# A change to a kernel

A Trainium2 kernel in raw Bass. Each change is traced through the code before it is run; then its result is given, and at the end why.

## The inputs

From the reference program:

~~~python
kernel_name = 'mk_metaformer_d4_conv_nhwc256_r4_afb31f'
~~~

The reference program's inputs, by name, type and shape:

~~~text
x: float32 [16, 16, 16, 64]
L0_conv_w1: float32 [64]
L0_conv_b1: float32 [1]
L0_conv_w2: float32 [64]
L0_conv_b2: float32 [1]
L0_conv_w3: float32 [64]
L0_conv_b3: float32 [1]
L0_ffn_attention_mask: float32 [8, 1, 1, 1024]
L0_ffn_wr: float32 [64, 1]
L0_ffn_br: float32 [1]
L0_ffn_w1: float32 [64, 256]
L0_ffn_b1: float32 [256]
L0_ffn_w2: float32 [256, 64]
L0_ffn_b2: float32 [64]
L1_conv_om_kernel: float32 [3, 3, 64, 27]
L1_conv_om_bias: float32 [27]
L1_conv_kernel: float32 [576, 64]
L1_conv_bias: float32 [64]
L1_ffn_gate_w: float32 [64, 8]
L1_ffn_gate_b: float32 [8]
L1_ffn_W1: float32 [8, 64, 128]
L1_ffn_b1: float32 [8, 128]
L1_ffn_W2: float32 [8, 128, 64]
L1_ffn_b2: float32 [8, 64]
L2_conv_W: float32 [64, 64]
L2_ffn_router_w: float32 [8, 64]
L2_ffn_w1: float32 [8, 64, 64]
L2_ffn_b1: float32 [8, 64]
L2_ffn_w2: float32 [8, 64, 64]
L2_ffn_b2: float32 [8, 64]
L3_conv_w: float32 [64, 64, 3, 3]
L3_conv_b: float32 [64]
L3_conv_u1: complex64 [64, 1, 1, 1]
L3_conv_u2: complex64 [1, 64, 1, 1]
L3_conv_u3: complex64 [1, 1, 3, 1]
L3_ffn_Wr: float32 [64, 8]
L3_ffn_br: float32 [8]
L3_ffn_ln_g: float32 [8, 64]
L3_ffn_ln_b: float32 [8, 64]
L3_ffn_W1: float32 [8, 64, 256]
L3_ffn_b1: float32 [8, 256]
L3_ffn_W2: float32 [8, 256, 64]
L3_ffn_b2: float32 [8, 64]
~~~

## The kernel

This version passes the check below. Parts that the changes do not touch are left out, as marked.

~~~python
from contextlib import ExitStack
import concourse.bass as bass
from concourse import mybir
F32 = mybir.dt.float32
F32R = mybir.dt.float32r
BF16 = mybir.dt.bfloat16
I32 = mybir.dt.int32
ALU = mybir.AluOpType
ACT = mybir.ActivationFunctionType
AX = mybir.AxisListType
P = 128
C = 64
IMG = 16
NT = 4
BLK = NT * P
PIX = IMG * IMG
E = 8
NB = 8
TAPS = 9
KEEP = PIX // 2 - 1
PARTS = 3
HALF = IMG // 2
QUAD = 32
EPS_C, EPS_T = 1e-6, 1e-5
EPS_OF = [EPS_C, EPS_T, EPS_C, EPS_T, EPS_C, EPS_T, EPS_C, EPS_T]
PADDED = (2, 6)
SPLIT0 = {0: 0, 1: 8, 2: 16, 3: 24, 5: 32, 6: 40, 7: 48}
MOE = {3: 8, 5: 4, 7: 16}
CHUNK0 = {1: 0, 3: 16, 5: 80, 7: 112}
MOE0 = {3: 0, 5: 8, 7: 16}
PAIRS = E // 2
# ... lines 32 to 34 left out
SPLITS = {2: 2, 3: 16, 7: 20}
CREDIT = 2
PAIR_CREDIT = 4
def units_of(s):
    if s == 5:
        return [(c,) for c in range(MOE[s])]
    return [(c, c + 1) for c in range(0, MOE[s], 2)]
def weight_of(s, c):
    if s != 7:
        return c
    j, r = c // 4, c % 4
    return 2 * (2 * j + r % 2) + r // 2
def pair_of(s, c):
    return {3: c // 2, 5: c, 7: c // 4}[s]
def metaformer(nc, a, out):
    ctx = ExitStack()
    with ctx:
        def sb(name, shape, dt=F32):
            return ctx.enter_context(nc.sbuf_tensor(name, shape, dt))
        def sem(name):
            return ctx.enter_context(nc.semaphore(name))
        banks = ctx.enter_context(nc.psum_tensor("banks", [P, 8, 512], F32))
        bank = [banks[:, i, :] for i in range(8)]
        X = sb("X", [P, NB * NT, C])
        V = [sb(f"V{u}", [P, NT, C]) for u in range(2)]
        XN = sb("XN", [P, NT, C])
        VT = [sb(f"VT{u}", [C, BLK]) for u in range(2)]
        VS = [sb(f"VS{u}", [P, BLK], F32R) for u in range(2)]
# ... lines 63 to 72 left out
        VP = [sb(f"VP{u}", [P, 2, IMG + 2, IMG + 2], F32R) for u in range(2)]
# ... lines 74 to 85 left out
        before = sb("before", [P, 2, PIX])
# ... lines 87 to 125 left out
        XV = sb("XV", [P, NT, C])
        tmp = sb("tmp", [P, NT, C])
        cwide_rows = sb("cwide", [P, PAIRS * BLK])
        OMK = view(cwide_rows, 1536, (TAPS, 3 * TAPS))
# ... lines 130 to 134 left out
        KC = sb("KC", [P, TAPS, C])
# ... lines 136 to 142 left out
        HB = [sb(f"HB{u}", [P, NT * TAPS, P], BF16) for u in range(2)]
        HT = sb("HT", [P, 2, 2, BLK], BF16)
        XR = sb("XR", [P, 3, BLK])
        S = view(scratch, 0, (3, 2, BLK))
        Z = [view(region, u * NT * TAPS * C, (NT, TAPS * C)) for u in range(2)]
# ... lines 148 to 179 left out
        VM = [sb(f"VM{u}", [P, PIX]) for u in range(2)]
# ... lines 181 to 199 left out
        U = sb("U", [C, 3, TAPS + 1])
# ... lines 201 to 244 left out
        omt_psum = sem("omt_psum")
        omt_ready = sem("omt_ready")
        yt_ready = sem("yt_ready")
        y_turned = sem("y_turned")
# ... lines 249 to 284 left out
        ht_psum = sem("ht_psum")
        ht_ready = sem("ht_ready")
        xr_psum = sem("xr_psum")
        xr_ready = sem("xr_ready")
# ... lines 289 to 305 left out
        def row(ap):
            return ap.rearrange("(o n) -> o n", o=1)
        def col(ap):
            return ap.rearrange("(n o) -> n o", o=1)
        def bcast(ap, n):
            return row(ap).to_broadcast([n, ap.shape[0]])
# ... lines 312 to 357 left out
        def trips(eng, s, body):
            with eng.Fori(0, NB // 2 - 1) as i:
                body(i, s, s, 0)
            body(NB // 2 - 1, s, s + 1, NB)
        ctx.enter_context(nc.allow_non_contiguous_dma(reason="small vectors onto partitions"))
        block = ctx.enter_context(nc.Block())
        def pair(p):
            return banks[:, 2 + 2 * p:4 + 2 * p, :]
        def turned_hats(j):
            return bank[7][:, j * BLK // 2:(j + 1) * BLK // 2].bitcast(BF16)
        def inside(u, j, h):
            return VP[u][j * C:(j + 1) * C, :, 1 + h * IMG // 2:1 + (h + 1) * IMG // 2, 1:IMG + 1]
# ... lines 370 to 390 left out
            def link(ins):
                steps[0] += 1
                ins.then_inc(pool_step, 1)
                pool.wait_ge(pool_step, steps[0])
# ... lines 395 to 431 left out
            def add(out, x, y):
                link(pool.tensor_tensor(out, x, y, ALU.add))
            def sub(out, x, y):
                link(pool.tensor_tensor(out, x, y, ALU.subtract))
            def mul(out, x, y):
                link(pool.tensor_tensor(out, x, y, ALU.mult))
            def sum3(out, v):
                part = [v[:, :, j] if len(v.shape) == 3 else v[:, :, :, j] for j in range(3)]
                add(out, part[0], part[1])
                add(out, out, part[2])
            def over(v, n, axis):
                w = v.rearrange("p (o h w) -> p o h w", o=1, h=1) if axis == 0 else v.rearrange("p (o h w) -> p o h w", o=1, w=1)
                return w.to_broadcast([P, n, 3, 3])
            mhw = Mm[:].rearrange("p r (h w) -> p r h w", h=3)
            cp4 = cp[:].rearrange("p a r (h w) -> p a r h w", h=3)
            def products(v, axis):
                for r2 in range(2):
                    ins = pool.tensor_tensor(cp4[:, :, r2], mhw, over(v[:, r2], 2, axis), ALU.mult)
                link(ins)
            def d_step():
                products(vc, 1)
                sub(cs[:, 0], cp[:, 1, 0], cp[:, 0, 1])
                add(cs[:, 1], cp[:, 0, 0], cp[:, 1, 1])
                sum3(dc[:, 0], cs[:].rearrange("p r (h w) -> p r w h", h=3))
# ... lines 456 to 475 left out
            def times_q(t):
                for r2 in range(2):
                    ins = pool.tensor_tensor(cp[0:C, r2], t[:, r2:r2 + 1, 0:TAPS].to_broadcast([C, 2, TAPS]), qv[0:C], ALU.mult)
                link(ins)
            def sum9(out):
                v = cs[0:C].rearrange("p r (h w) -> p r h w", h=3)
                add(cs3[0:C], v[:, :, :, 0], v[:, :, :, 1])
                add(cs3[0:C], cs3[0:C], v[:, :, :, 2])
                add(out[:], cs3[0:C, :, 0], cs3[0:C, :, 1])
                add(out[:], out[:], cs3[0:C, :, 2])
            def squares(count):
                mul(sqv[:, 0:count], dc[:, 0:count], dc[:, 0:count])
                add(sq3[:, 0:count], sqv[:, 0:count, 0], sqv[:, 0:count, 1])
                sum3(nsq[:, 0:count], sq3[:, 0:count])
# ... lines 490 to 516 left out
            def rewind():
                pool.sem_clear(pool_step)
                steps[0] = 0
            def sigma_start():
                pool.wait_ge(sigma_loaded, 16 * len(sigma_loads))
                link(pool.tensor_scalar(vb[:, 1:2], vb[:, 1:2], -1.0, None, ALU.mult))
                link(pool.tensor_copy(vc[:], ubc[:].rearrange("p h r -> p r h")))
                pool.nop().then_inc(ch_req, 1)
            def sigma_matrix():
                pool.wait_ge(ch_act, 2)
                link(pool.tensor_copy(Mm[:].rearrange("p r k -> p (r k)"), msum[:, 0:2 * TAPS]))
                rewind()
            def sigma():
                d_step()
                squares(1)
                link(pool.tensor_tensor(nrm[:, 0:1], nsq[:, 0:1], half[:, 0:1], ALU.pow))
                link(pool.tensor_scalar(scl[:, 0:1], nrm[:, 0:1], 1e-12, None, ALU.add))
                link(pool.tensor_tensor(scl[:, 1:2], nsq[:, 0:1], minus1[:, 0:1], ALU.pow))
                pool.tensor_tensor(invsig[:], scl[:, 0:1], scl[:, 1:2], ALU.mult).then_inc(sig_ready, 1)
            def prep(b, s):
                if s == 8:
                    return
                pool.wait_ge(var_ready, b + (NB * s + 1))
                pool.tensor_tensor(rstd[:], vareps[:], neghalf[:], ALU.pow).then_inc(rstd_ready, 1)
            def prep_token(b, s):
                if s == 7:
                    pool.wait_ge(var2_ready, b + 1)
                    pool.tensor_tensor(rstd[:], vareps[:], neghalf[:], ALU.pow).then_inc(rstd2_ready, 1)
            def powers(m, s):
                pool.wait_ge(lg_ready, m + 1)
                if s == 3:
                    pool.tensor_tensor(ex[:].rearrange("p t e -> p (t e)"), euler[:],
                                       lg[:].rearrange("p t e -> p (t e)"), ALU.pow).then_inc(ex_ready, 1)
                else:
                    pool.tensor_tensor(ex2[:], euler[:, 0:NT], m2[:], ALU.pow).then_inc(ex_ready, 1)
# ... lines 552 to 585 left out
            def split(hi, raw, lo, first=None):
                link(pool.tensor_copy(hi, raw))
                pool.tensor_tensor(lo, raw, (first or hi).bitcast(F32), ALU.subtract).then_inc(split_ready, 1)
# ... lines 589 to 612 left out
                    powers(MOE0[s], s)
                prep(1, s)
                prep_token(1, s)
                if s == 0:
                    front()
                    rewind()
                if s == 1:
                    pool.wait_ge(w_loaded, 16 * len(loads))
                    split(KC_hi[:], KC[:].rearrange("p k f -> p (k f)"), KC_lo[:])
                    split(OMK_cols[:, :, 0, 0:3 * TAPS], OMK, OMK_cols[:, :, 1, 0:3 * TAPS])
                    rewind()
                if s == 6:
                    sigma()
                    rewind()
                trips(pool, s, body)
        @block.scalar
        def _(act):
            def copy_turned(dst, ready):
                for h in range(2):
                    ins = act.activation(dst.rearrange("c (m h n) -> c m h n", m=2, h=2)[:, :, h, :],
                                         bank[6][h * C:(h + 1) * C, 0:2 * P].rearrange("c (m n) -> c m n", m=2), ACT.Copy)
                ins.then_inc(ready, 1)
            def copy_padded(u, ready):
                for h in range(2):
                    ins = act.activation(inside(u, 0, h), bank[6][h * C:(h + 1) * C, 0:2 * P].rearrange("c (m y x) -> c m y x", m=2, x=IMG),
                                         ACT.Copy)
                ins.then_inc(ready, 1)
            def pad(b, s, u):
                act.wait_ge(vt_ready, b + (NB * s + 1))
                act.activation(VP[u][:, :, 1:IMG + 1, 1:IMG + 1],
                               VS[u][:].rearrange("c (m y x) -> c m y x", m=2, y=IMG), ACT.Copy).then_inc(vp_ready, 1)
            def prep_router(b, s, u):
                act.wait_ge(v_turned, b + (NB * s + 1 + CREDIT))
                if s == 4:
                    act.activation(VM[u][:], bank[6][:, 0:PIX], ACT.Copy).then_inc(vt_ready, 1)
                if s == 7:
                    copy_turned(VT[u][:], vt_ready)
            def prep(b, s, u, padded=True, routed=False):
                if not routed:
                    prep_router(b, s, u)
                if s == 7:
                    act.wait_ge(xn_turned, b + 1)
                if s == 6:
                    copy_padded(u, hi_ready)
                elif s in SPLIT0:
                    copy_turned(VS[u][0:C], hi_ready)
                if s == 2 and padded:
                    pad(b, s, u)
            def taps_of(at, v):
                n = (TAPS + 1 - v) // 2
                return at[v * C:(v + 1) * C, 256:256 + 2 * n].rearrange("p (j r) -> p r j", r=2)
            def places(t, v):
                return t.rearrange("p r (j v) -> p r j v", v=2)[:, :, 0:(TAPS + 1 - v) // 2, v]
            def slot1(n, at):
                act.wait_ge(ch_pe, n * 3 + 3)
                for v in range(2):
                    ins = act.activation(places(T1[:], v), taps_of(at, v), ACT.Copy)
                ins.then_inc(ch_act, 1)
            def slot2(n, at):
                act.wait_ge(ch_pe, n * 3 + 4)
                for v in range(2):
                    act.activation(places(U[:, 0:1, :], v), taps_of(at, v)[:, 1:2, :], ACT.Copy, scale=-1.0)
                for v in range(2):
                    ins = act.activation(places(U[:, 1:3, :], v), taps_of(at, v), ACT.Copy)
                ins.then_inc(ch_act, 1)
            def slot3(n, at):
                act.wait_ge(ch_pe, n * 3 + 5)
                act.activation(msum[:], at[:, 280:280 + 2 * TAPS + 4], ACT.Copy).then_inc(ch_act, 1)
            def prep_ahead(i, u, s, s_next, wrap):
                if u == 0 and s_next < 8:
                    prep(i * 2 + 2 - wrap, s_next, 0)
                elif u == 1 and not wrap:
                    prep(i * 2 + 3, s, 1)
            def gate_stage(i, s, s_next, wrap):
                for u in range(2):
                    b = i * 2 + u
                    act.wait_ge(a_bias, b + 1)
                    for t in range(NT):
                        ins = act.activation(Ex[:, t, :], bank[2 * u][:, (t // 2) * PIX:(t // 2 + 1) * PIX], ACT.Exp,
                                             bias=ebias[:, t:t + 1], scale=x1[:, t:t + 1],
                                             accum_out=den[:, t:t + 1])
                    ins.then_inc(a_exp, 1)
                    (slot1 if u == 0 else slot3)(i + STEP0[s], bank[7])
                    act.wait_ge(a_feat, b + 1)
                    act.activation(egate[:], feats[:], ACT.Exp, scale=-1.0).then_inc(a_gate, 1)
                    if u == 0:
                        slot2(i + STEP0[s], bank[7])
                    prep_ahead(i, u, s, s_next, wrap)
            def hidden(i, u, s, c, func, bias):
                per = 2 if s == 1 else MOE[s]
                n = i * (2 * per) + (CHUNK0[s] + u * per + c)
                act.wait_ge(h_psum, n + 1)
                act.wait_ge(l2_done, n + 1)
                slot = (u * per + c) % 4
                act.activation(hid[:, slot, :], bank[c % 2][:, :], func, bias=bias).then_inc(h_ready, 1)
            def topk_stage(i, s, s_next, wrap):
                for u in range(2):
                    b = i * 2 + u
                    for c in range(2):
                        hidden(i, u, s, c, ACT.Gelu_apprx_tanh, b1b[:, c:c + 1])
                    act.wait_ge(b_ranked, i * 2 + (u + 1))
                    for t in range(NT):
                        ins = act.activation(Sg[:, t, :], wrow[:, (t // 2) * PIX:(t // 2 + 1) * PIX], ACT.Sign,
                                             bias=wneg[:, t:t + 1], accum_out=signs[u][:, t:t + 1])
                    ins.then_inc(b_signs, 1)
                    (slot1 if u == 0 else slot3)(i + STEP0[s], bank[7])
                    act.wait_ge(l2_done, i * 4 + (2 * u + 2 + 4))
                    act.wait_ge(pair_turned, b + 1)
                    act.activation(ct[:], bank[5][:, :], ACT.Identity, bias=b2b[:]).then_inc(pair_copied, 1)
                    if u == 0:
                        slot2(i + STEP0[s], bank[7])
                    prep_ahead(i, u, s, s_next, wrap)
            def offsets_out(b):
                act.wait_ge(omt_psum, b + 1)
                act.activation(omt[:], bank[7][0:2 * QUAD, :], ACT.Identity, bias=omb[:]).then_inc(omt_ready, 1)
            def hats_start(b):
                act.wait_ge(om_ready, b + 1)
                om = bank[7][:, 0:P].rearrange("p (t f) -> p t f", t=NT)
                act.activation(offs[:], om[:, :, 0:2 * TAPS], ACT.Copy)
                act.activation(emask[:], om[:, :, 2 * TAPS:3 * TAPS], ACT.Exp, scale=-1.0).then_inc(emask_ready, 1)
            def hats_abs(b):
                flat = hats[:].rearrange("p a n g -> p (a n g)")
                act.wait_ge(dist_ready, b + 1)
                act.activation(flat, flat, ACT.Abs).then_inc(dist_abs, 1)
            def hats_relu(b):
                flat = hats[:].rearrange("p a n g -> p (a n g)")
                act.wait_ge(dist_abs, b + 1)
                act.activation(flat, flat, ACT.Relu, bias=1.0, scale=-1.0).then_inc(hat_made, 1)
            def hats_part(g, v, q):
                act.wait_ge(hat_ready, g + (q + 1))
                act.activation(HB[v][:].rearrange("p n (a r) -> p a n r", a=4)[:, :, :, HALF * q:HALF * (q + 1)],
                               (hats if q == 0 else rest)[:], ACT.Copy).then_inc(hb_ready, 1)
            def z_out(g, v, t, p):
                act.wait_ge(z_psum, g + 1)
                act.activation(Z[v][:, t, :].rearrange("p (h n) -> p h n", h=2),
                               pair(p)[:, :, 0:TAPS * C // 2], ACT.Copy).then_inc(z_copied, 1)
            def ht_out(g, slot, taps):
                act.wait_ge(ht_psum, g + 1)
                act.activation(HT[:, slot, 0:taps, :].rearrange("r k n -> r (k n)"),
                               bank[7][:, 0:taps * BLK // 2].bitcast(BF16), ACT.Copy).then_inc(ht_ready, 1)
            def xr_out(n, k):
                act.wait_ge(xr_psum, n + 1)
                act.wait_ge(s_ready, n + 1)
                act.activation(XR[:, k % 3, :], bank[0][:, :], ACT.Copy).then_inc(xr_ready, 1)
            def deform_start(s):
                for u in range(2):
                    gaps = HB[u][:].rearrange("p n (a r) -> p (n a) r", a=4)[:, :, PARTS * HALF:]
                    act.activation(gaps, ones[:, 0:1].rearrange("p (n o) -> p n o", o=1).to_broadcast([P, 4 * NT * TAPS, QUAD - PARTS * HALF]),
                                   ACT.Copy, scale=0.0)
                offsets_out(0)
                z_out(0, 0, 0, 0)
                hats_start(0)
                z_out(1, 0, 1, 1)
                hats_abs(0)
                hats_relu(0)
                prep(1, s, 1)
                for t in range(2, NT):
                    z_out(t, 0, t, t % 2)
                hats_part(0, 0, 0)
                hats_part(0, 0, 1)
                ht_out(0, 0, 2)
                xr_out(0, 0)
                ht_out(1, 1, 2)
                xr_out(1, 1)
                offsets_out(1)
            def deform_stage(i, s, s_next, wrap):
                for u in range(2):
                    b = i * 2 + u
                    v = 1 - u
                    more = u == 0 or not wrap
                    n = i * (2 * TAPS) + u * TAPS
                    g = i * 10 + 5 * u
                    z = i * (2 * NT) + (u + 1) * NT
                    hb = i * 4 + 2 * (u + 1)
                    if more:
                        hats_start(b + 1)
                    xr_out(n + 2, 2)
                    if more:
                        z_out(z, v, 0, v)
                        hats_abs(b + 1)
                    ht_out(g + 2, (5 * u + 2) % 2, 2)
                    xr_out(n + 3, 3)
                    slot1(b + STEP0[s], bank[6])
                    if more:
                        hats_relu(b + 1)
                    ht_out(g + 3, (5 * u + 3) % 2, 2)
                    xr_out(n + 4, 4)
                    if more:
                        z_out(z + 1, v, 1, v)
                    if u == 0:
                        prep(i * 2 + 2 - wrap, s_next, 0, padded=False)
                    elif not wrap:
                        prep(i * 2 + 3, s, 1, padded=False)
                    xr_out(n + 5, 5)
                    if more:
                        hats_part(hb, v, 0)
                    ht_out(g + 4, (5 * u + 4) % 2, 1)
                    xr_out(n + 6, 6)
                    if more:
                        z_out(z + 2, v, 2, v)
                        hats_part(hb, v, 1)
                    xr_out(n + 7, 7)
                    slot2(b + STEP0[s], bank[6])
                    if not wrap:
                        pad(b + 2, s, u)
                    xr_out(n + 8, 8)
                    if more:
                        ht_out(g + 5, (5 * u + 5) % 2, 2)
                        z_out(z + 3, v, 3, v)
                    slot3(b + STEP0[s], bank[6])
                    if more:
                        xr_out(n + 9, 9)
                        ht_out(g + 6, (5 * u + 6) % 2, 2)
                        xr_out(n + 10, 10)
                    if not wrap:
                        offsets_out(b + 2)
            def gelus(i, u, s, unit):
                per = MOE[s]
                for c in unit:
                    n = i * (2 * per) + (CHUNK0[s] + u * per + c)
                    w = weight_of(s, c)
                    act.wait_ge(h_psum, n + 1)
                    act.wait_ge(l2_done, n + 1)
                    act.activation(hid[:, c % 4, :], bank[c % 2][:, :], ACT.Gelu, bias=b1[s][:, w:w + 1]).then_inc(h_ready, 1)
            def cw_out(m):
                act.wait_ge(cw_turned, m + 1)
                act.activation(cwT[:], bank[4][0:2 * E, :], ACT.Copy).then_inc(cwt_ready, 1)
            def wide_out(p, j):
                act.wait_ge(wide_psum, p + 1)
                act.wait_ge(pair_used, p + 1)
                act.activation(cwide[:, j, :], bank[4][:, :], ACT.Copy).then_inc(wide_copied, 1)
            def expert_start(s):
                if s == 7:
                    act.wait_ge(set_vec, 4)
                gelus(0, 0, s, units_of(s)[0])
                cw_out(MOE0[s])
                prep(1, s, 1)
            def expert_stage(i, s, s_next, wrap):
                units = units_of(s)
                for u in range(2):
                    m = i * 2 + (MOE0[s] + u)
                    p = i * (2 * PAIRS) + (PAIR0[s] + u * PAIRS)
                    more = u == 0 or not wrap
                    for q, unit in enumerate(units):
                        j = pair_of(s, unit[0])
                        if q == 0 or pair_of(s, units[q - 1][0]) != j:
                            wide_out(p + j, j)
                        if q + 1 < len(units):
                            gelus(i, u, s, units[q + 1])
                        if s in STEP0 and q == 0:
                            (slot1 if u == 0 else slot3)(i + STEP0[s], bank[6])
                        if s in STEP0 and u == 0 and q == 2:
                            slot2(i + STEP0[s], bank[6])
                        if s == 7 and more and not (wrap and u == 0) and q == 5:
                            prep_router(i * 2 + (u + 2), s, u)
                    if u == 0 and s_next < 8:
                        prep(i * 2 + 2 - wrap, s_next, 0, routed=(s == 7))
                    elif u == 1 and not wrap:
                        prep(i * 2 + 3, s, 1, routed=(s == 7))
                    if more:
                        cw_out(m + 1)
                        gelus(i, u + 1, s, units[0])
            def similarities(m, u):
                for j in range(2):
                    act.wait_ge(e_psum, m + (j + 1))
                    act.activation(relu[u][:, j, :], bank[2 * u + j][:, :], ACT.Relu).then_inc(relu_ready, 1)
                act.wait_ge(relu_ready, m + 2)
                act.activation(sim[u].rearrange("p m n -> p (m n)"), relu[u].rearrange("p m n -> p (m n)"),
                               ACT.Square).then_inc(sim_ready, 1)
            def attention_stage(i, s, s_next, wrap):
                for u in range(2):
                    if u == 0 or not wrap:
                        similarities(i * 4 + 2 * (u + 1), 1 - u)
                    act.wait_ge(ya_psum, i * 2 + (u + 1))
                    act.activation(ya[:], bank[4 + u][:, 0:PIX], ACT.Copy).then_inc(ya_ready, 1)
                    prep_ahead(i, u, s, s_next, wrap)
            def conv_stage(i, s, s_next, wrap):
                for u in range(2):
                    prep_ahead(i, u, s, s_next, wrap)
            act.preload_act_table(ACT.Exp)
            for dst, src in sigma_loads:
                act.dma_start(dst, src).then_inc(sigma_loaded, 16)
            for dst, src in gate_loads[C]:
                act.dma_start(dst, src).then_inc(gate_loaded, 16)
            prep(0, 0, 0)
            act.wait_ge(ko_loaded, 16)
            slot2(-1, bank[5])
            act.wait_ge(ch_pe, 2)
            act.activation(msum[:, 0:2 * TAPS], bank[5][:, 280:280 + 2 * TAPS], ACT.Copy).then_inc(ch_act, 1)
            act.activation(Ko_taps[:], Ko[:].rearrange("o i k -> o k i"), ACT.Copy).then_inc(set_act, 1)
            prep(1, 0, 1)
            trips(act, 0, gate_stage)
            act.preload_act_table(ACT.Gelu_apprx_tanh)
            prep(1, 1, 1)
            trips(act, 1, topk_stage)
            act.preload_act_table(ACT.Exp)
            deform_start(2)
            trips(act, 2, deform_stage)
            act.preload_act_table(ACT.Gelu)
            for s, stage in enumerate((expert_stage, attention_stage, expert_stage, conv_stage, expert_stage), 3):
                if s in MOE:
                    expert_start(s)
                else:
                    prep(1, s, 1)
                if s == 4:
                    similarities(0, 0)
                trips(act, s, stage)
        @block.tensor
        def _(pe):
            pe.sem_inc(v_turned, CREDIT)
            pe.sem_inc(l2_done, 4)
            pe.sem_inc(pair_turned, 1)
            pe.sem_inc(s_used, 3)
            pe.wait_ge(consts_ready, 1)
            pe.wait_ge(ko_loaded, 16)
            for k in range(TAPS):
                ins = pe.transpose(bank[k // 8][0:C, (k % 8) * C:(k % 8 + 1) * C], Ko[:, :, k], ident[0:C, 0:C])
            ins.then_inc(set_pe, 1)
            def turned_weights():
                pe.transpose(bank[5][0:C, 0:E], wgrow[:], ident[0:E, 0:E])
                for j in range(2):
                    ins = pe.transpose(bank[5][0:C, E * (j + 1):E * (j + 2)], lng[:, j, :], ident[0:E, 0:E])
                ins.then_inc(set_pe, 1)
            def last_bias():
                pe.wait_ge(set_vec, 3)
# ... lines 938 to 951 left out
            def contract(vec, at):
                m = at[:, 280:280 + 2 * TAPS].rearrange("p (r k) -> p r k", r=2)
                pe.matmul(m, vec[:, 0:1].to_broadcast([C, P]), U[:, 0:2, 0:TAPS], start=True, stop=False)
                pe.matmul(m, vec[:, 1:2].to_broadcast([C, P]), U[:, 1:3, 0:TAPS], start=False, stop=True).then_inc(ch_pe, 1)
            def slot1(n, at, part=None):
                if part != 1:
                    pe.wait_ge(ch_req, n * 3 + 1)
                    pe.matmul(at[:, 276:277], ones[0:C, 0:P], ones[0:C, 0:1], start=True, stop=True)
                times(Ko_taps, va, at, part)
            def slot2(n, at, part=None):
                if part != 1:
                    pe.wait_ge(ch_act, n * 3 + 3)
                    pe.wait_ge(ch_req, n * 3 + 2)
                    pe.matmul(at[:, 298:300], ones[0:C, 0:P], bsq[:], start=True, stop=True)
                times(Ki, vb, at, part)
            def slot3(n, at):
                pe.wait_ge(ch_act, n * 3 + 4)
                pe.wait_ge(ch_req, n * 3 + 3)
                pe.matmul(at[:, 300:302], ones[0:C, 0:P], asq[:], start=True, stop=True)
                contract(au, at)
            def sigma_start():
                pe.wait_ge(set_vec, 1)
                pe.wait_ge(ch_req, 1)
                times(Ki, vb, bank[5])
                pe.wait_ge(ch_act, 1)
                pe.wait_ge(sigma_loaded, 16 * len(sigma_loads))
                contract(va, bank[5])
            def turn_v(b, s, u):
                if s or not isinstance(b, int) or b:
                    pe.wait_ge(vt_ready, b + NB * s)
                if s == 7 and (not isinstance(b, int) or b):
                    pe.wait_ge(xt_ready, b)
                pe.wait_ge(v_ready, b + (NB * s + 1))
                for m in range(2):
                    ins = pe.transpose(bank[6][:, m * P:(m + 1) * P], V[u][:, 2 * m:2 * m + 2, :].rearrange("p t c -> p (t c)"),
                                       ident[:])
                ins.then_inc(v_turned, 1)
            def turn_xn(b, s, u):
                if s == 7:
                    pe.wait_ge(xn_ready, b + 1)
                    pe.wait_ge(vt_ready, b + (NB * s + 1))
                    for m in range(2):
                        ins = pe.transpose(bank[6][:, m * P:(m + 1) * P], XN[:, 2 * m:2 * m + 2, :].rearrange("p t c -> p (t c)"),
                                           ident[:])
                    ins.then_inc(xn_turned, 1)
            def prep(b, s, u):
                turn_v(b, s, u)
                turn_xn(b, s, u)
            def prep_ahead(part, i, u, s, s_next, wrap):
                if u == 0 and s_next < 8:
                    part(i * 2 + 2 - wrap, s_next, 0)
                elif u == 1 and not wrap:
                    part(i * 2 + 3, s, 1)
            def exact(out, hi, lo, u):
                pe.matmul(out, hi, VS[u][:], start=True, stop=False)
                return pe.matmul(out, lo, VS[u][:], start=False, stop=True)
            def tokens(u, t):
                return VS[u][:, t * P:(t + 1) * P].bitcast(F32)
            def gate_rows(u):
                for j in range(2):
                    exact(bank[2 * u + j][:, :], rep_hi[:, j, :], rep_lo[:, j, :], u)
            def gate_cols(u):
                for t in range(NT):
                    ins = pe.matmul(bank[4 + u][:, t:t + 1], tokens(u, t), gcol[:, 1:2], start=True, stop=True)
                ins.then_inc(a_rows, 1)
            def gate_start(s):
                pe.wait_ge(vt_ready, 1)
                gate_rows(0)
                pe.wait_ge(gate_loaded, 16 * (len(gate_loads[0]) + len(gate_loads[C])))
                gate_cols(0)
                prep(1, s, 1)
                pe.wait_ge(set_act, 1)
                pe.wait_ge(ch_act, 2)
            def gate_stage(i, s, s_next, wrap):
                for u in range(2):
                    b = i * 2 + u
                    (slot1 if u == 0 else slot3)(i + STEP0[s], bank[7])
                    if u == 0 or not wrap:
                        pe.wait_ge(vt_ready, b + 2)
                        pe.wait_ge(block_done, b + 2)
                        gate_rows(1 - u)
                        gate_cols(1 - u)
                    if u == 0:
                        slot2(i + STEP0[s], bank[7])
                    prep_ahead(prep, i, u, s, s_next, wrap)
            def topk_stage(i, s, s_next, wrap):
                for u in range(2):
                    b = i * 2 + u
                    pe.wait_ge(vt_ready, b + (NB * s + 1))
                    pe.wait_ge(block_done, b + (NB * s + 1))
                    exact(bank[2 + u][:, :], rep_hi[:, 2, :], rep_lo[:, 2, :], u).then_inc(b_row, 1)
                    for c in range(2):
                        pe.wait_ge(h_ready, i * 4 + (2 * u + c + 1))
                        exact(bank[c][:, :], W1_hi[1][:, c, :], W1_lo[1][:, c, :], u).then_inc(h_psum, 1)
                    (slot1 if u == 0 else slot3)(i + STEP0[s], bank[7])
                    pe.wait_ge(h_ready, i * 4 + (2 * u + 2 + CREDIT))
                    for c in range(2):
                        pe.matmul(bank[5][c * C:(c + 1) * C, :], W2b[:, c, :], hid[:, 2 * u + c, :],
                                  start=True, stop=True, skip_group_check=True).then_inc(l2_done, 1)
                    pe.wait_ge(pair_copied, b + 1)
                    pe.wait_ge(block_done, b + (NB * s + CREDIT))
                    for t in range(NT):
                        ins = pe.matmul(bank[4][:, t * C:(t + 1) * C], ct[:, t * P:(t + 1) * P], fold[:],
                                        start=True, stop=True)
                    ins.then_inc(pair_turned, 1)
                    if u == 0:
                        slot2(i + STEP0[s], bank[7])
                    if u == 1 and wrap:
                        pe.wait_ge(ch_act, i * 3 + (3 * STEP0[s] + 5))
                    prep_ahead(prep, i, u, s, s_next, wrap)
            def window(u, m, k):
                return VP[u][:, m, k // 3:k // 3 + IMG, k % 3:k % 3 + IMG]
            def offsets(v):
                om = bank[7][0:2 * QUAD, :]
                for k in range(TAPS):
                    ins = pe.matmul(om, OMK_cols[:, k, :, :].rearrange("p j f -> p (j f)"), window(v, slice(0, 2), k),
                                    start=(k == 0), stop=(k == TAPS - 1))
                ins.then_inc(omt_psum, 1)
            def turn_offsets():
                for t in range(NT):
                    ins = pe.matmul(bank[7][:, QUAD * t:QUAD * (t + 1)], omt[:, t * P:(t + 1) * P], fold_quads[:],
                                    start=True, stop=True)
                ins.then_inc(om_ready, 1)
            def turn_output(dst):
                for h in range(2):
                    ins = pe.transpose(dst.rearrange("p (m h c) -> p h m c", m=2, h=2)[:, h], yt[:, h * P:(h + 1) * P], ident[:])
                ins.then_inc(y_turned, 1)
            def z_tile(v, t, p):
                n = TAPS * C // 2
                for h in range(2):
                    for j, kernel in enumerate((KC_hi, KC_lo)):
                        ins = pe.matmul(pair(p)[:, h, 0:n], VS[v][:, t * P:(t + 1) * P], kernel[:, h * n:(h + 1) * n],
                                        start=(j == 0), stop=(j == 1))
                ins.then_inc(z_psum, 1)
            def turn(k0, taps, v):
                for j in range(taps):
                    for t in range(NT):
                        ins = pe.transpose(turned_hats(j)[:, t * P:(t + 1) * P], HB[v][:, t * TAPS + k0 + j, :], identb[:])
                ins.then_inc(ht_psum, 1)
            def spread_tap(slot, j, p):
                quads = ((slice(0, QUAD), pair(p)[:, 0, :]), (slice(QUAD, 2 * QUAD), pair(p)[:, 1, :]),
                         (slice(2 * QUAD, 4 * QUAD), bank[0][:, :]))
                for q, (rows, out) in enumerate(quads):
                    ins = pe.matmul(out, spread[rows, :], HT[rows, slot, j, :], start=True, stop=True)
                    if q:
                        ins.then_inc((None, yr_psum, xr_psum)[q], 1)
            def gather(n, k, v):
                pe.wait_ge(s_ready, n + 1 + 3)
                for h in range(2):
                    for m in range(2):
                        ins = pe.matmul(bank[1][m * C:(m + 1) * C, 0:PIX], Z[v][:, 2 * m + h, k * C:(k + 1) * C],
                                        S[:, k % 3, h, m * PIX:(m + 1) * PIX], start=(k == 0 and h == 0),
                                        stop=(k == TAPS - 1 and h == 1), skip_group_check=True)
                ins.then_inc(s_used, 1)
            def deform_start(s):
                pe.wait_ge(split_ready, SPLITS[s])
                pe.wait_ge(vp_ready, 1)
                offsets(0)
                z_tile(0, 0, 0)
                pe.wait_ge(omt_ready, 1)
                turn_offsets()
                z_tile(0, 1, 1)
                prep(1, s, 1)
                for t in range(2, NT):
                    pe.wait_ge(z_copied, t - 1)
                    z_tile(0, t, t % 2)
                pe.wait_ge(emask_ready, 1)
                pe.wait_ge(vp_ready, 2)
                pe.wait_ge(hb_done, 1)
                pe.wait_ge(hb_ready, 2)
                turn(0, 2, 0)
                pe.wait_ge(ht_ready, 1)
                pe.wait_ge(z_copied, NT - 1)
                spread_tap(0, 0, 0)
                turn(2, 2, 0)
                pe.wait_ge(xr_ready, 1)
                pe.wait_ge(z_copied, NT)
                spread_tap(0, 1, 1)
                pe.wait_ge(ht_ready, 2)
                offsets(1)
            def deform_stage(i, s, s_next, wrap):
                for u in range(2):
                    b = i * 2 + u
                    v = 1 - u
                    more = u == 0 or not wrap
                    n = i * (2 * TAPS) + u * TAPS
                    g = i * 10 + 5 * u
                    z = i * (2 * NT) + (u + 1) * NT
                    step = b + STEP0[s]
                    def z_next(t, k):
                        pe.wait_ge(s_ready, n + (k + 1 + 3))
                        z_tile(v, t, (u + k) % 2)
                    def spread_on(k):
                        turned, j = (k // 2, k % 2) if k < TAPS else (5, k - TAPS)
                        pe.wait_ge(ht_ready, g + (turned + 1))
                        pe.wait_ge(xr_ready, n + k)
                        pe.wait_ge(s_ready, n + (k - 2 + 1 + 3))
                        if more and k in (3, 5, 7, 9):
                            pe.wait_ge(z_copied, z + (k - 1) // 2)
                        spread_tap((5 * u + turned) % 2, j, (u + k) % 2)
                    def turn_pair(p):
                        pe.wait_ge(ht_ready, g + p)
                        turn(2 * p, 1 if p == 4 else 2, u)
                    pe.wait_ge(block_done, b + (NB * s + CREDIT))
                    gather(n, 0, u)
                    if more:
                        pe.wait_ge(omt_ready, b + 2)
                        turn_offsets()
                    spread_on(2)
                    slot1(step, bank[6], 0)
                    if more:
                        z_next(0, 1)
                    gather(n + 1, 1, u)
                    if more:
                        pe.wait_ge(emask_ready, b + 2)
                    turn_pair(2)
                    spread_on(3)
                    slot1(step, bank[6], 1)
                    gather(n + 2, 2, u)
                    turn_pair(3)
                    spread_on(4)
                    if more:
                        z_next(1, 3)
                    gather(n + 3, 3, u)
                    pe.wait_ge(ch_act, step * 3 + 3)
                    if u == 0:
                        prep(i * 2 + 2 - wrap, s_next, 0)
                    elif not wrap:
                        prep(i * 2 + 3, s, 1)
                    spread_on(5)
                    gather(n + 4, 4, u)
                    turn_pair(4)
                    spread_on(6)
                    pe.wait_ge(vt_ready, b + (NB * s + 3) if more else NB * s + NB + 1)
                    slot2(step, bank[6], 0)
                    if more:
                        z_next(2, 5)
                    gather(n + 5, 5, u)
                    spread_on(7)
                    slot2(step, bank[6], 1)
                    gather(n + 6, 6, u)
                    spread_on(8)
                    if more:
                        pe.wait_ge(hb_ready, i * 4 + 2 * (u + 2))
                        pe.wait_ge(hb_done, b + 2)
                        pe.wait_ge(ht_ready, g + 5)
                        turn(0, 2, v)
                        z_next(3, 7)
                    gather(n + 7, 7, u)
                    slot3(step, bank[6])
                    if more:
                        spread_on(9)
                        pe.wait_ge(ht_ready, g + 6)
                        turn(2, 2, v)
                    gather(n + 8, 8, u)
                    if more:
                        spread_on(10)
                    pe.wait_ge(yt_ready, b + 1)
                    turn_output(bank[1][:, PIX:2 * PIX])
                    if not wrap:
                        pe.wait_ge(vp_ready, b + 3)
                        pe.wait_ge(ht_ready, g + 7)
                        offsets(u)
            def logits(m, s, u):
                for t in range(NT):
                    v = VT[u][:, t * P:(t + 1) * P] if s == 7 else tokens(u, t)
                    ins = pe.matmul(bank[7][:, E * t:E * (t + 1)], v, Wg[s][:], start=True, stop=True)
                ins.then_inc(logits_ready, 1)
            def warm(out, count):
                for _ in range(count):
                    pe.matmul(out, ident[:], before[:].rearrange("p t n -> p (t n)"), start=True, stop=True)
            def first(i, u, s, unit):
                per = MOE[s]
                for c in unit:
                    n = i * (2 * per) + (CHUNK0[s] + u * per + c)
                    w = weight_of(s, c)
                    pe.wait_ge(h_ready, n + 1)
                    exact(bank[c % 2][:, :], W1_hi[s][:, w, :], W1_lo[s][:, w, :], u % 2).then_inc(h_psum, 1)
            def second(i, u, s, q):
                per, units = MOE[s], units_of(s)
                unit = units[q]
                j = pair_of(s, unit[0])
                p = i * (2 * PAIRS) + (PAIR0[s] + u * PAIRS + j)
                opens = q == 0 or pair_of(s, units[q - 1][0]) != j
                closes = q + 1 == len(units) or pair_of(s, units[q + 1][0]) != j
                pe.wait_ge(h_ready, i * (2 * per) + (CHUNK0[s] + u * per + unit[-1] + 1 + CREDIT))
                if opens:
                    pe.wait_ge(pair_used, p + (PAIR_CREDIT - 1))
                for c in unit:
                    w = weight_of(s, c)
                    h = c % 2
                    y = bank[2 + j % 2][:, :] if s == 5 else bank[2 + j % 2][h * C:(h + 1) * C, :]
                    ins = pe.matmul(y, W2[s][:, w, :], hid[:, c % 4, :], start=opens, stop=closes, skip_group_check=True)
                    ins.then_inc(l2_done, 1)
            def turn_cw(m, p, u):
                pe.wait_ge(cw_ready, m + 1)
                pe.wait_ge(wide_copied, p + 1)
                for t in range(NT):
                    ins = pe.transpose(bank[4][0:2 * E, t * P:(t + 1) * P], cw[u][:, t, :].bitcast(F32), ident[:])
                ins.then_inc(cw_turned, 1)
            def widen(m, p, j):
                if j == 0:
                    pe.wait_ge(cwt_ready, m + 1)
                else:
                    pe.wait_ge(wide_copied, p + 1)
                pe.matmul(bank[4][:, :], select[:, j, :], cwT[:], start=True, stop=True).then_inc(wide_psum, 1)
            def turn_back(b, m, s, u):
                pe.wait_ge(sum_ready, m + 1)
                pe.wait_ge(block_done, b + (NB * s + CREDIT))
                for t in range(NT):
                    ins = pe.matmul(bank[5][:, t * C:(t + 1) * C], summed[u][:, t * P:(t + 1) * P], fold[:],
                                    start=True, stop=True)
                ins.then_inc(out_psum, 1)
            def expert_start(s):
                if s == 7:
                    pe.wait_ge(xt_ready, 1)
                else:
                    pe.wait_ge(vt_ready, NB * s + 1)
                if s != 5:
                    pe.wait_ge(split_ready, SPLITS[s])
                first(0, 0, s, units_of(s)[0])
                pe.wait_ge(vt_ready, NB * s + 1)
                logits(MOE0[s], s, 0)
                if s == 3:
                    turned_weights()
                warm(bank[4], 2)
                pe.wait_ge(lg_ready, MOE0[s] + 1)
                if s == 3:
                    last_bias()
                warm(bank[4], 2)
                turn_cw(MOE0[s], PAIR0[s], 0)
                prep(1, s, 1)
            def expert_stage(i, s, s_next, wrap):
                units = units_of(s)
                for u in range(2):
                    b = i * 2 + u
                    m = b + MOE0[s]
                    p = i * (2 * PAIRS) + (PAIR0[s] + u * PAIRS)
                    more = u == 0 or not wrap
                    for q, unit in enumerate(units):
                        j = pair_of(s, unit[0])
                        if q == 0 or pair_of(s, units[q - 1][0]) != j:
                            widen(m, p + j, j)
                        if q + 1 < len(units):
                            first(i, u, s, units[q + 1])
                        if q == 0 and more:
                            pe.wait_ge(vt_ready, b + (NB * s + 2))
                            pe.wait_ge(lg_ready, m + 1)
                            logits(m + 1, s, 1 - u)
                        second(i, u, s, q)
                        if s in STEP0 and q == 0:
                            if not more:
                                pe.wait_ge(vt_ready, NB * (s + 1) + 1)
                            (slot1 if u == 0 else slot3)(i + STEP0[s], bank[6])
                        if s in STEP0 and u == 0 and q == 2:
                            slot2(i + STEP0[s], bank[6])
                        if s == 7 and q == 5:
                            prep_ahead(turn_v, i, u, s, s_next, wrap)
                    if s in STEP0:
                        pe.wait_ge(ch_act, i * 3 + (3 * STEP0[s] + (4 if u == 0 else 5)))
                    if s != 7:
                        prep_ahead(turn_v, i, u, s, s_next, wrap)
                    prep_ahead(turn_xn, i, u, s, s_next, wrap)
                    if more:
                        turn_cw(m + 1, p + PAIRS, 1 - u)
                        if s == 7:
                            pe.wait_ge(xt_ready, b + 2)
                        first(i, u + 1, s, units[0])
# ... lines 1320 to 1333 left out
            def attention_start(s):
                attention_products(0)
                prep(1, s, 1)
# ... lines 1337 to 1358 left out
            def convolve(b, u):
                pe.wait_ge(vt_ready, b + (6 * NB + 1))
                pe.wait_ge(yt_ready, b + (NB - 1))
                for k in range(TAPS):
                    ins = pe.matmul(bank[4 + u][:, :], Ki_cols[:, k, :, :].rearrange("p j o -> p (j o)"),
                                    window(u, slice(0, 2), k), start=(k == 0), stop=(k == TAPS - 1))
                ins.then_inc(y_ready, 1)
            def conv_start(s):
                convolve(0, 0)
                prep(1, s, 1)
# ... lines 1369 to 1405 left out
            def mark(ins):
                steps[0] += 1
                ins.then_inc(vec_step, 1)
            def settle():
                vec.wait_ge(vec_step, steps[0])
            def link(ins):
                mark(ins)
                settle()
            def rewind():
                if steps[0]:
                    settle()
                vec.sem_clear(vec_step)
                steps[0] = 0
# ... lines 1419 to 1423 left out
            def kernel_columns():
                vec.wait_ge(set_pe, 1)
                mark(vec.tensor_copy(Ki[:, 0:8, :].rearrange("i k o -> i (k o)"), bank[0][0:C, :]))
                mark(vec.tensor_copy(Ki[:, 8, :], bank[1][0:C, 0:C]))
                settle()
                vec.nop().then_inc(set_vec, 1)
# ... lines 1430 to 1459 left out
            def later_weights():
                vec.wait_ge(w_loaded, 16 * len(loads))
                link(vec.tensor_copy(W1_hi[1][:], W1[1]))
                vec.tensor_tensor(W1_lo[1][:], W1[1], W1_hi[1][:].bitcast(F32), ALU.subtract).then_inc(set_vec, 1)
                rewind()
            def turned_weights():
                vec.wait_ge(set_pe, 2)
                for rows in (slice(0, C), slice(C, P)):
                    mark(vec.tensor_copy(Wg[5][rows], bank[5][0:C, 0:E]))
                    mark(vec.tensor_copy(lngT[rows], bank[5][0:C, E:3 * E].rearrange("c (j e) -> c j e", j=2)))
                settle()
                vec.nop().then_inc(set_vec, 1)
            def last_bias():
                vec.wait_ge(set_pe, 3)
                vec.tensor_tensor(b1[7][:], b1[7][:], bank[5][:, PIX:PIX + MOE[7]], ALU.add).then_inc(set_vec, 1)
# ... lines 1475 to 1482 left out
            def prep_stats(b, s):
                if s == 0 and not isinstance(b, int):
                    vec.wait_ge(x_loaded, 16 * (NB - 2))
                stats_of(lambda t: X[:, bass.ds(b * NT + t, 1), :].rearrange("p o c -> p (o c)"), EPS_OF[s], var_ready)
            def prep_norm(b, s, u):
                prep_values(b, s, u)
                prep_token(b, s, u)
# ... lines 1490 to 1531 left out
            def split_behind(i, u, s, s_next, wrap):
                if u == 0:
                    prep_split(i * 2 + 1, s, 1)
                elif wrap:
                    prep_split(0, s_next, 0)
                else:
                    prep_split(i * 2 + 2, s, 0)
            def xblock(b):
                return X[:, bass.ds(b * NT, NT), :]
# ... lines 1541 to 1620 left out
            def hats_masked(b):
                vec.wait_ge(hat_made, b + 1)
                settle()
                link(vec.tensor_tensor(hats[:, 0:2], hats[:, 0:2],
                                       mask[:].rearrange("p t (k o e) -> p o (t k) e", o=1, e=1).to_broadcast([P, 2, NT * TAPS, HALF]),
                                       ALU.mult))
                vec.nop().then_inc(hat_ready, 1)
# ... lines 1628 to 1642 left out
            def products(n, k, p):
                vec.wait_ge(yr_psum, n + 1)
                vec.wait_ge(xr_ready, n + 1)
                vec.wait_ge(s_used, n + 1)
                xr = XR[:, k % 3, :].rearrange("p (o n) -> p o n", o=1).to_broadcast([P, 2, BLK])
                vec.tensor_tensor(S[:, k % 3], pair(p), xr, ALU.mult).then_inc(s_ready, 1)
# ... lines 1649 to 1659 left out
            def deform_stage(i, s, s_next, wrap):
                for u in range(2):
                    b = i * 2 + u
                    v = 1 - u
                    more = u == 0 or not wrap
                    ahead = (i * 2 + 2 - wrap, s_next, 0) if u == 0 else (i * 2 + 3, s, 1)
                    n = i * (2 * TAPS) + u * TAPS
                    hb = i * 4 + 2 * (u + 1)
                    def product(k):
                        products(n + k, k, (u + k) % 2)
                    if more:
                        prep_stats(*ahead[0:2])
                        hats_distances(b + 1)
                    product(2)
                    if more:
                        prep_norm(*ahead)
                    product(3)
                    if more:
                        hats_masked(b + 1)
                    product(4)
                    if more:
                        prep_split(*ahead)
                    product(5)
                    if more:
                        hats_rest(hb, v)
                    product(6)
                    if more:
                        hats_last(hb, v)
                    product(7)
                    product(8)
                    if more:
                        product(9)
                    vec.wait_ge(s_used, n + (TAPS + 3))
                    vec.tensor_scalar(yt[:], bank[1][:, 0:PIX], kcb[:], None, ALU.add).then_inc(yt_ready, 1)
                    vec.wait_ge(y_turned, b + 1)
                    vec.tensor_tensor(xblock(b), xblock(b), bank[1][:, PIX:2 * PIX].rearrange("p (t c) -> p t c", t=NT),
                                      ALU.add).then_inc(block_done, 1)
                    if more:
                        product(10)
                    rewind()
                    vec.wait_ge(block_done, b + (NB * s + 1 + CREDIT))
            def wide(ap):
                return ap.rearrange("p (t o) -> p t o", o=1).to_broadcast([P, NT, E])
# ... lines 1703 to 1802 left out
            def scale_of(u):
                return inv2[u][:].rearrange("p (t o) -> p t o", o=1).to_broadcast([P, NT, C])
# ... lines 1805 to 1861 left out
_SPLIT = {"L3_conv_u1": "u1", "L3_conv_u2": "u2", "L3_conv_u3": "u3"}
_UNUSED = ("L0_ffn_attention_mask",)
def kernel(**inputs):
# ... lines 1865 to 1870 left out
    for name, value in inputs.items():
# ... lines 1872 to 1878 left out
        args[name] = nc.dram_tensor(f"in_{name}", v.shape, _mybir.dt.from_np(v.dtype), kind="ExternalInput").ap()
    out = nc.dram_tensor("out_0", inputs["x"].shape, _mybir.dt.float32, kind="ExternalOutput").ap()
# ... lines 1881 to 1884 left out
~~~

## The check

Each version is built for the chip and then run in the instruction-level simulator with its race detector on. The run must end, and the outputs must be finite and agree with the reference within bounds. A version can fail by a data race, a semaphore race, a deadlock, NaN or inf, wrong values, a read of memory that it has not written, or a refusal by the build. The simulator fills memory that was never written with NaN and refuses most reads of bytes that still belong to an earlier tile.

## Change 1, to the kernel above

~~~diff
--- before.py
+++ after.py
@@ -770,11 +770,11 @@
                     z_out(t, 0, t, t % 2)
                 hats_part(0, 0, 0)
                 hats_part(0, 0, 1)
+                offsets_out(1)
                 ht_out(0, 0, 2)
                 xr_out(0, 0)
                 ht_out(1, 1, 2)
                 xr_out(1, 1)
-                offsets_out(1)
             def deform_stage(i, s, s_next, wrap):
                 for u in range(2):
                     b = i * 2 + u
@@ -1117,6 +1117,8 @@
                     z_tile(0, t, t % 2)
                 pe.wait_ge(emask_ready, 1)
                 pe.wait_ge(vp_ready, 2)
+                offsets(1)
+                pe.wait_ge(omt_ready, 2)
                 pe.wait_ge(hb_done, 1)
                 pe.wait_ge(hb_ready, 2)
                 turn(0, 2, 0)
@@ -1127,8 +1129,6 @@
                 pe.wait_ge(xr_ready, 1)
                 pe.wait_ge(z_copied, NT)
                 spread_tap(0, 1, 1)
-                pe.wait_ge(ht_ready, 2)
-                offsets(1)
             def deform_stage(i, s, s_next, wrap):
                 for u in range(2):
                     b = i * 2 + u
@@ -1156,6 +1156,7 @@
                     gather(n, 0, u)
                     if more:
                         pe.wait_ge(omt_ready, b + 2)
+                        pe.wait_ge(ht_ready, g + 2)
                         turn_offsets()
                     spread_on(2)
                     slot1(step, bank[6], 0)
~~~

### Trace

1. The diff, in order.
- ACT `deform_start`: `offsets_out(1)` moves from the end to just after `hats_part(0, 0, 1)`. It touches bank 7 rows 0 to 63, `omt`, `omt_psum` and `omt_ready`.
- PE `deform_start`: `offsets(1)` and a new `wait_ge(omt_ready, 2)` go after the `vp_ready` 2 wait. They touch bank 7 rows 0 to 63, `VP[1]` and `OMK_cols`.
- PE `deform_start`: the tail `wait_ge(ht_ready, 2)` and `offsets(1)` go.
- PE `deform_stage`: `wait_ge(ht_ready, g + 2)` is added before `turn_offsets()`, under `more`.

2. ACT move, for a cycle. Can ACT stand in `offsets_out(1)` while PE waits for something behind it? ACT needs `omt_psum` ≥ 2. Before the moved `offsets(1)`, PE needs `split_ready` 2, `vp_ready` 1, `omt_ready` 1, `z_copied` 1 and 2, `emask_ready` 1 and `vp_ready` 2, besides prep's waits. On ACT, `offsets_out(0)`, `z_out(0..3)`, `hats_start(0)` and `prep(1, s, 1)` with its `pad` all stand before the move. So PE reaches `offsets(1)` and raises `omt_psum` to 2. ACT first passes `hats_part(0, 0, 1)`, which needs `hat_ready` 2 from VectorE. VectorE's `deform_start` is left out. In the old order PE's first `turn` waited for `hb_ready` 2, hence for that `hat_ready`, so VectorE raised it without any PE work from `turn(0, 2, 0)` on. The new PE wait precedes the same `turn` and asks only for ACT's next instruction. No cycle closes.

3. PE, bank 7 before the moved `offsets(1)`. Does it overwrite something unread? The earlier content is `turn_offsets()` for block 0, columns 0 to 127, read by `hats_start(0)` twice. Its second activation increments `emask_ready`. PE waits `emask_ready` 1 first, and ACT is strict FIFO by the Trainium skill's TensorE page; the earlier copy to `offs` stands ahead in that queue. The `turn(0, 2, 0)` that formerly came next wrote the whole bank under this same wait, so the protected range is no smaller.

4. Operands of the moved `offsets(1)`. `window(1, slice(0, 2), k)` reads all of `VP[1]`. `pad(1, s, 1)` writes the interior and takes `vp_ready` to 2, which is waited directly above. `OMK_cols` was covered by `split_ready` at the head of the function, and `offsets(0)` has already used it. The nine matmuls start at k=0 and stop at k=8 with nothing between them, so no other `first_mm` enters this group.

5. After `offsets(1)`, `turn(0, 2, 0)` writes bank 7 columns 0 to 255 as fp32 words, the j=0 half, and the j=1 half with it. ACT must have read all 64 rows by 512 columns. `offsets_out(1)` increments `omt_ready` from 1 to 2 on completion, and PE waits for 2. Without that wait the bank would collide; with it the read is ordered before the write.

6. `omt` itself. `offsets_out(1)` overwrites the block 0 value that `turn_offsets()` read as its stationary operand. Those matmuls precede `offsets(1)` in PE order. The TensorE page says matmuls start and complete in program order, so `omt_psum` 2 implies that they are finished. Does anything overwrite the block 1 value before its use? The next writer is `offsets_out(2)`, which needs `omt_psum` 3, raised by `offsets(0)` at the end of stage i=0, u=0, well after that stage's `turn_offsets()`.

7. Removed tail wait. `ht_ready` 2 protected `turn(2, 2, 0)` data in bank 7 until `ht_out(1, 1, 2)` had copied it. The next bank 7 writer is now the stage's `turn_offsets()`. At i=0, u=0: g=0, so the new wait is for 2, exactly that copy. `gather(n, 0, u)` between them writes bank 1 only. Is 2 reachable? ACT does `ht_out(0)`, `xr_out(0)`, `ht_out(1)`, `xr_out(1)`; `xr_out` needs PE's `spread_tap` calls, already issued, and `s_ready` 1 and 2, waits that are unchanged.

8. Later trips of that wait. i=0, u=1: g=5, value 7; `offsets(0)` already waited `g + 7` = 7. i=1, u=0: g=10, value 12, equal to the preceding 5+7. i=3, u=0: g=30, value 32, matched by g=25 plus 7. At i=3, u=1 `more` is false and the wait is absent. It is redundant after the first trip and cannot stall.

9. Remaining bank 7 order in stage 0. `hats_start(1)` waits `om_ready` 2 and reads the new offsets; `turn_pair(2)` waits `emask_ready` 2 and `ht_ready` 2 as before. Counts of `omt_psum`, `omt_ready` and `om_ready` per block are unchanged, each from a single engine, so no wait gains a second source.

10. No fault was found. The riskiest new access is `turn(0, 2, 0)` right behind `offsets(1)` in bank 7, closed by `pe.wait_ge(omt_ready, 2)`; the next is the first `turn_offsets()`, closed by `pe.wait_ge(ht_ready, g + 2)`. The forecast is a pass, with the unseen VectorE `deform_start` as the residual doubt.

Verdict before the run: it passes the check (chance of passing: 93 in 100).

### Result

The version passed the check. It also gave the right result on a Trainium2 chip.

## Why change 1 passed

A near version failed with a data race:

~~~text
PsumBankConflict: PSUM bank conflict (core 0): PE WRITE(banks) and the earlier Activation READ(banks) both use PSUM bank 7, partitions 0-31, and nothing orders them: the earlier instruction is Activation instruction #220 and engine PE is only synchronized with Activation instructions through #219.
Prior Instruction I-1913 : ACT Activation wait:S[ht_psum]>=2 out=[dt.bfloat16@HT_set+1024:[[2048, 128], [1, 1024]]] in=[dt.bfloat16@banks_set+7168:[[8192, 128], [1, 1024]], 0, 1, 0] func=ActivationFunctionType.Copy  update:S[ht_ready]++1
[cut]
~~~

From that version to this one:

~~~diff
--- before.py
+++ after.py
@@ -1157,4 +1157,5 @@
                     if more:
                         pe.wait_ge(omt_ready, b + 2)
+                        pe.wait_ge(ht_ready, g + 2)
                         turn_offsets()
                     spread_on(2)
~~~

The most fragile place is the first `turn_offsets()` in `deform_stage`, which writes bank 7 columns 0 to 127 on all partitions. Shortly before, `turn(2, 2, 0)` filled bank 7, and ACT's `ht_out(1, 1, 2)` reads it back. Change 1 moves `offsets(1)` ahead of both turns, so the `ht_ready` wait that stood before it at the end of PE's `deform_start` goes too. `pe.wait_ge(omt_ready, b + 2)` shows only that `offsets_out(1)` has finished, and ACT now runs that before both `ht_out` calls.

With g = 0, `pe.wait_ge(ht_ready, g + 2)` waits for 2, the increment of that second `ht_out`. The near version lacks only this line. Its message names ACT instruction #220, which waits `S[ht_psum]>=2` and updates `ht_ready`: that is `ht_out(1, 1, 2)`. The message does not name the PE write; by the printed code it is that `turn_offsets()`, the only PE write to bank 7 between `turn(2, 2, 0)` and the `ht_ready` 2 wait in `spread_on(2)`. PE is ordered only through #219, likely `xr_out(0, 0)`, reached by `pe.wait_ge(xr_ready, 1)`.

The rule is the PSUM page's: two engines may not access one bank and quadrant at the same time, so bank sharing needs a semaphore. The message applies it to bank 7, partitions 0-31. Earlier in the prologue, `pe.wait_ge(omt_ready, 2)` keeps `turn(0, 2, 0)` off the bank until `offsets_out(1)` has read it.

The trace in hindsight. The forecast was right. Step 7 decided it: it took the removed tail wait, found `turn_offsets()` to be the next bank 7 writer, and closed it with the new wait at g = 0, value 2. The near version's message confirms that hazard. Step 8's values recount correctly: 7, 12 and 32, each equal to the earlier `g + 7` wait. Step 2 rested partly on the left-out VectorE `deform_start`, inferring from the old order that `hat_ready` 2 needs no later PE work; the completed run settles that doubt, which step 10 named as the residual one. Step 10 ranked `turn(0, 2, 0)` as riskiest and this access second; the only near version shown failed at bank 7 against `ht_out(1, 1, 2)`, which fits the second.

To carry over. When the writes and copies of a shared PSUM bank are reordered, find the new last reader before each next writer on another engine, and check that the writer is ordered after that reader, for example by a wait on the reader's semaphore at the value it reaches, as with `ht_ready` 2 here.
